# A change to a kernel

A Trainium2 kernel in Tile. Each change is traced through the code before it is run; then its result is given, and at the end why.

## The inputs

The reference program's inputs, by name, type and shape:

~~~text
x: float32 [16, 256, 256]
ctx_1024: float32 [16, 256, 256]
mask_BxS2_bk1: bool [16, 256]
L0_attn_A: float32 [64, 64]
L0_attn_Bm: float32 [256, 64]
L0_attn_W_imp: float32 [256, 64]
L0_attn_W_router: float32 [64, 256]
L0_attn_compress: float32 [64, 256, 128]
L0_attn_K: float32 [8192, 128]
L0_attn_V: float32 [8192, 256]
L0_xattn_Wq: float32 [256, 1024]
L0_xattn_Wkv: float32 [256, 2048]
L0_xattn_Wo: float32 [1024, 256]
L0_xattn_bo: float32 [256]
L0_ffn_controller: float32 [256, 32, 4]
L0_ffn_f1: float32 [256, 32, 4, 32]
L0_ffn_bias: float32 [32, 4, 32]
L0_ffn_f2: float32 [32, 4, 32, 256]
~~~

## The kernel

This version passes the check below. Parts that the changes do not touch are left out, as marked.

~~~python
from contextlib import ExitStack
from functools import partial
import concourse.bass as bass
import concourse.tile as tile
from concourse import mybir
from concourse._compat import with_exitstack
F32 = mybir.dt.float32
FR = mybir.dt.float32r
BF = mybir.dt.bfloat16
U32 = mybir.dt.uint32
U8 = mybir.dt.uint8
AF = mybir.ActivationFunctionType
ALU = mybir.AluOpType
AX = mybir.AxisListType
PSUM = bass.MemoryType.PSUM
DRAM = bass.MemoryType.DRAM
B, S, D, T = 16, 256, 256, 4096
NT = T // 128
R, NC, NK, SD = 128, 64, 8192, 64
H, DH = 16, 64
E5 = 148.4131591025766
EM5 = 0.006737946999085467
@with_exitstack
def decoder(ctx, tc, x, xT, cT, mT, A, AT, BmT, WiT, WrT, comp, KT, V, Wq, Wkv, Wo, bo,
            ctl, f1, fb, f2, ident, tie, bd4, out):
    nc = tc.nc
    vec, act, pool, pe, sp = nc.vector, nc.scalar, nc.gpsimd, nc.tensor, nc.sync
    def mm3(ps, lh, ll, rh, rl, start, stop):
        pe.matmul(ps, lh, rh, start=start, stop=False)
        pe.matmul(ps, lh, rl, start=False, stop=False)
        pe.matmul(ps, ll, rh, start=False, stop=stop)
    cst = ctx.enter_context(tc.tile_pool(name="cst", bufs=1))
    dr = ctx.enter_context(tc.tile_pool(name="dr", bufs=1, space=DRAM))
    idt = cst.tile([128, 128], F32, name="idt")
    sp.dma_start(idt, ident)
    mhalf = cst.tile([128, 1], F32, name="mhalf")
    pool.memset(mhalf, -0.5)
    scd = dr.tile([2, B, 128, 128], F32, name="scd")
    wks = dr.tile([128, 2, 2, 2048], F32, name="wks")
    x1d = [dr.tile([256, D], F32, name=f"x1d{b}") for b in range(B)]
    x1td = [dr.tile([128, 2, S], F32, name=f"x1td{b}") for b in range(B)]
    khd = [dr.tile([2, 64, H, S], F32, name=f"khd{p}") for p in range(B // 2)]
    kld = [dr.tile([2, 128, 8, S], F32, name=f"kld{p}") for p in range(B // 2)]
    vsd = [dr.tile([512, 1024], F32, name=f"vsd{p}") for p in range(B // 2)]
    zd = [dr.tile([2, 4, 256], F32, name=f"zd{m}") for m in range(2 * B)]
    rd = [dr.tile([2048], F32, name=f"rd{m}") for m in range(2 * B)]
    x2d = [dr.tile([256, D], F32, name=f"x2d{b}") for b in range(B)]
    pmd = [dr.tile([128, 256], F32, name=f"pmd{b}") for b in range(B)]
    itd = dr.tile([128, 128, D], F32, name="itd")
    def ln_stats(y, sm):
        st = sm.tile([128, 6], F32, name="ln_st", tag="ln_st")
        vec.bn_stats(st, y)
        mv = sm.tile([128, 2], F32, name="ln_mv", tag="ln_mv")
        vec.bn_aggr(mv, st)
        rs = sm.tile([128, 1], F32, name="ln_rs", tag="ln_rs")
        pool.tensor_scalar(rs, mv[:, 1:2], 1e-5, None, ALU.add)
        pool.tensor_tensor(rs, rs, mhalf, ALU.pow)
        return mv, rs
    def ln_apply(dst, y, st):
        vec.tensor_scalar(dst, y, st[0][:, 0:1], st[1], ALU.subtract, ALU.mult)
    def layernorm(dst, y, sm):
        ln_apply(dst, y, ln_stats(y, sm))
    def split(hdst, ldst, f):
        act.copy(hdst, f)
        pool.tensor_tensor(ldst, f, hdst, ALU.subtract)
    def routing(KTh, KTl, wqh, wql):
        with ExitStack() as es:
            ent = lambda **k: es.enter_context(tc.tile_pool(**k))
# ... lines 69 to 75 left out
            bank = lambda p, tag: p.tile([128, 512], F32, name=tag, tag=tag)
            Tk = p1.tile([128, 2, 2, 64], F32, name="sq")
# ... lines 78 to 80 left out
            bmt = p1.tile([64, 256], F32, name="bmt")
            sp.dma_start(bmt, BmT)
            wr = p1.tile([128, 2, 64], F32, name="wr")
            sp.dma_start(wr, WrT.rearrange("(c p) n -> p c n", p=128))
            xf = p1.tile([128, 2, T], F32, name="xf")
            for g in range(8):
                sp.dma_start(xf[:, :, g * 512:(g + 1) * 512], xT[:, g * 512:(g + 1) * 512].rearrange("(c p) t -> p c t", p=128))
            wit = p1.tile([64, 256], F32, name="wit")
            sp.dma_start(wit, WiT)
            hpm = p1.tile([128, 2, 16, 32], F32, name="hpm")
            pool.memset(hpm, 0.0)
            w2 = p1.tile([128, 32], F32, name="w2")
            pool.memset(w2, 0.0)
            def load_comp(c, cf=None):
                if cf is None:
                    cf = cp.tile([128, 2048], F32, name="cf")
                sp.dma_start(cf, comp[:, c * 2048:(c + 1) * 2048])
                cfs.append(cf)
            cfs = []
            for c in range(16):
                kf = kp.tile([128, 512], F32, name="kf", bufs=4)
# ... lines 102 to 106 left out
            for c in range(4):
                kf = kp.tile([128, 512], F32, name="kf", bufs=4)
# ... lines 109 to 111 left out
            for c in range(8):
                kf = kp.tile([128, 512], F32, name="kf", bufs=4)
                t = kp.tile([128, 2, 512], FR, name="wt", bufs=2)
# ... lines 115 to 119 left out
            for k in range(7):
# ... lines 121 to 124 left out
                t1 = p1.tile([128, 2, 2, 64], F32, name=f"sq{k}")
                vec.tensor_copy(t1, ps[:, 0:256].rearrange("p (x a e) -> p x a e", x=2, a=2))
                sq.append(t1)
            def powers(k0, nm):
                st = p1.tile([128, 16, 64], F32, name=f"st{nm}")
                vec.tensor_copy(st[0:64, 0, :], idt[0:64, 0:64])
                vec.tensor_copy(st[64:128, 0, :], idt[64:128, 64:128])
                for k in range(4):
                    m = 1 << k
                    ps = bank(ps_c, "chain")
                    pe.matmul(ps[:, 0:m * 64], sq[k0 + k][0:64, 1].rearrange("p a e -> p (a e)"),
                              st[0:64, 0:m, :].rearrange("p k e -> p (k e)"), start=True, stop=True)
                    vec.tensor_copy(st[:, m:2 * m, :].rearrange("p k e -> p (k e)"), ps[:, 0:m * 64])
                return st
            pB = powers(4, "b")
            W2 = p1.tile([128, 2, 16, 64], F32, name="W2")
# ... lines 141 to 152 left out
            vS = p1.tile([128, 16, 16], F32, name="vS")
# ... lines 154 to 163 left out
            er = p1.tile([128, NT, 64], F32, name="er")
            mx = p1.tile([128, NT], F32, name="mx")
            for g in range(NT // 8):
# ... lines 167 to 172 left out
                rs = p1.tile([128, 512], F32, name="rs", bufs=2)
# ... lines 174 to 189 left out
            hT = p1.tile([64, 16], F32, name="hT")
# ... lines 191 to 206 left out
            nm = p1.tile([128, 1], F32, name="nm")
            vec.tensor_reduce(nm, ips[:, 0:256], AX.X, ALU.max)
            vec.tensor_scalar(nm, nm, -1.0, None, ALU.mult)
            il = p1.tile([128, 256], F32, name="il")
            ss = p1.tile([128, 1], F32, name="ss")
# ... lines 212 to 221 left out
            for i in range(4):
                for hf in range(2):
                    for j in range(4):
                        b = j * 4 + i
                        pe.matmul(nps[j * 32:(j + 1) * 32, 0:64], hpm[:, hf, b, :], er[:, b * 2 + hf, :],
                                  start=(i == 0 and hf == 0), stop=(i == 3 and hf == 1), tile_position=(0, j * 32))
            load_comp(7, er.rearrange("p t n -> p (t n)"))
            nw = p1.tile([128, 2, 64], F32, name="nw")
            rn = p1.tile([128, 1], F32, name="rn")
            vec.tensor_reduce(rn, nps[:, 0:64], AX.X, ALU.add)
            vec.tensor_scalar(rn, rn, 1e-8, None, ALU.add)
            vec.reciprocal(rn, rn)
            vec.tensor_scalar(nw, nps[:, 0:64].unsqueeze(1).broadcast_to([128, 2, 64]), rn, None, ALU.mult)
            wps = bank(ps_a, "hps")
            pe.transpose(wps[:, 0:128], nw.rearrange("p a n -> p (a n)"), idt)
            for g in range(2):
                r = slice(g * 64, g * 64 + 64)
                vec.tensor_copy(w2[r, g * 16:g * 16 + 16].rearrange("n (j i) -> n j i", i=4),
                                wps[r, 0:128].rearrange("n (j q) -> n j q", j=4)[:, :, 0:4])
            scv = scd.rearrange("c b p r -> (c b) (p r)").rearrange("m (g q n) -> m g q n", q=4, n=512)
            for c in range(8):
                so = xf[:, 0, c * 512:(c + 1) * 512]
                ps = bank(ps_s, "scp")
                for q in range(4):
                    pe.matmul(ps[q * 32:(q + 1) * 32, :], w2, cfs[c][:, q * 512:(q + 1) * 512], start=True, stop=True,
                              tile_position=(0, q * 32))
                if c % 2:
                    act.copy(so, ps)
                else:
                    vec.tensor_copy(so, ps)
                if c % 4 == 3:
                    for q in range(4):
                        sp.dma_start(scv[:, c - 3:c + 1, q, :],
                                     xf[q * 32:(q + 1) * 32, 0, (c - 3) * 512:(c + 1) * 512].rearrange("m (g n) -> m g n", n=512))
    def layer_a(wqh, wql):
        with ExitStack() as es:
            ent = lambda **k: es.enter_context(tc.tile_pool(**k))
            kp = ent(name="a_k", bufs=1, side="right")
            KTh = kp.tile([128, NK], FR, name="KTh")
            KTl = kp.tile([128, NK], FR, name="KTl")
# ... lines 262 to 266 left out
            sm = ent(name="a_sm", bufs=6)
            psS = ent(name="psS", bufs=2, space=PSUM)
            psP = ent(name="psP", bufs=2, space=PSUM)
            psQ = ent(name="psQ", bufs=1, space=PSUM)
            psT = ent(name="psT", bufs=1, space=PSUM)
            def evac_split(ps):
                f = tp.tile([128, 512], F32, name="sf", bufs=4)
                t = tp.tile([128, 2, 512], FR, name="st", bufs=2)
                act.copy(f, ps)
                split(t[:, 0, :], t[:, 1, :], f)
                return t.bitcast(F32)
            cts = [None]
            vw_ = {}
            def load_pair(p):
                cth = tp.tile([128, 2, 512], FR, name="cth")
                ctl_ = tp.tile([128, 2, 512], FR, name="ctl")
                for dc in range(2):
                    f = tp.tile([128, 512], F32, name="sf", bufs=4)
                    sp.dma_start(f, cT[dc * 128:(dc + 1) * 128, p * 512:(p + 1) * 512])
                    split(cth[:, dc, :], ctl_[:, dc, :], f)
                cts[0] = cth, ctl_
            def k_unit(p, c):
                cth, ctl_ = cts[0]
                w = wp.tile([128, 2, 2, 128], FR, name="kw")
                sp.dma_start(w.bitcast(F32), wks[:, :, :, c * 128:(c + 1) * 128])
                ps = psP.tile([128, 512], F32, name="pj")
                for dc in range(2):
                    mm3(ps, w[:, 0, dc, :], w[:, 1, dc, :], cth[:, dc, :], ctl_[:, dc, :], dc == 0, dc == 1)
                t = evac_split(ps).rearrange("q l (b s) -> q l b s", b=2)
                for hp in range(2):
                    sp.dma_start(khd[p][:, :, 2 * c + hp, :].rearrange("b d s -> d b s"), t[hp * 64:(hp + 1) * 64, 0])
                sp.dma_start(kld[p][:, :, c, :].rearrange("b q s -> q b s"), t[:, 1])
            def v_unit(p, c, tt):
                cth, ctl_ = cts[0]
                if tt == 0:
                    vw_[c] = wp.tile([128, 2, 2, 256], FR, name="vw")
                    sp.dma_start(vw_[c].bitcast(F32), wks[:, :, :, 1024 + c * 256:1280 + c * 256])
                w = vw_[c]
                ps = psP.tile([128, 512], F32, name="pj")
                for k in range(2):
                    tk = slice(tt * 256 + k * 128, tt * 256 + k * 128 + 128)
                    for dc in range(2):
                        mm3(ps[:, k * 256:(k + 1) * 256], cth[:, dc, tk], ctl_[:, dc, tk],
                            w[:, 0, dc, :], w[:, 1, dc, :], dc == 0, dc == 1)
                f = tp.tile([128, 512], F32, name="sf", bufs=4)
                act.copy(f, ps)
                sp.dma_start(vsd[p][tt * 256:(tt + 1) * 256, c * 256:(c + 1) * 256].rearrange("(k q) n -> q k n", q=128),
                             f.rearrange("q (k n) -> q k n", k=2))
            def make_q(b):
                xb = tp.tile([128, 2, 256], F32, name="xb")
                sp.dma_start(xb, xT[:, b * 256:(b + 1) * 256].rearrange("(c p) s -> p c s", p=128))
                sc = tp.tile([128, 2, 128], F32, name="sc")
                sp.dma_start(sc, scd[:, b].rearrange("c p r -> p c r"))
                ps = psQ.tile([128, 512], F32, name="pq")
                for dc in range(2):
                    pe.matmul(ps[:, 0:256], sc[:, dc, :], xb[:, dc, :], start=(dc == 0), stop=(dc == 1))
                qh = tp.tile([128, 256], FR, name="qh", bufs=2)
                ql = tp.tile([128, 256], FR, name="ql", bufs=2)
                qf = tp.tile([128, 256], F32, name="qf")
                act.copy(qf, ps[:, 0:256])
                split(qh, ql, qf)
                qs[b] = qh, ql
            sqr = 1.0 / (float(R) ** 0.5)
            qs, s_, g_, y_ = {}, {}, {}, {}
            def score_chunk(n, c):
                qh, ql = qs[n // 2]
                tk = slice((n % 2) * 128, (n % 2) * 128 + 128)
                if c == 0:
                    s_[n] = ssp[n % 2].tile([128, NK], F32, name="s")
                ps = psS.tile([128, 1024], F32, name="ss")
                for k in range(2):
                    o = slice(c * 1024 + k * 512, c * 1024 + k * 512 + 512)
                    mm3(ps[:, k * 512:(k + 1) * 512], qh[:, tk], ql[:, tk], KTh[:, o], KTl[:, o], True, True)
                act.copy(s_[n][:, c * 1024:(c + 1) * 1024], ps)
            def topk_max(n):
                s = s_[n]
                m8 = sm.tile([128, 8], F32, name="m8")
                vec.max(m8, s)
                w = sm.tile([128, 8], F32, name="w")
                nm = sm.tile([128, 1], F32, name="nm")
                vec.tensor_scalar(nm, m8[:, 0:1], -sqr, None, ALU.mult)
                sw = sm.tile([128, 1], F32, name="sw")
                act.activation(w, m8, AF.Exp, bias=nm, scale=sqr, accum_out=sw)
                g_[n] = m8, w, sw
            def topk_index(n):
                m8, w, sw = g_[n]
                i8 = sm.tile([128, 8], U32, name="i8")
                vec.max_index(i8, m8, s_.pop(n))
                vec.reciprocal(sw, sw)
                vec.tensor_scalar(w, w, sw, None, ALU.mult)
                gs = []
                for k in range(8):
                    g = gp.tile([128, D], F32, name="g")
                    pool.indirect_dma_start(out=g, out_offset=None, in_=V,
                                            in_offset=bass.IndirectOffsetOnAxis(ap=i8[:, k:k + 1], axis=0))
                    gs.append(g)
                g_[n] = gs, w
            def load_x(n):
                y_[n] = tp.tile([128, D], F32, name="y", bufs=3)
                sp.dma_start(y_[n], x[n * 128:n * 128 + 128, :])
            def combine(n):
                gs, w = g_.pop(n)
                y = y_[n]
                if n == N - 1:
                    for k in range(8):
                        vec.scalar_tensor_tensor(y, gs[k], w[:, k:k + 1], y, ALU.mult, ALU.add)
                else:
                    for k in range(8):
                        act.activation(gs[k], gs[k], AF.Copy, scale=w[:, k:k + 1])
                        if k:
                            pool.tensor_tensor(gs[0], gs[0], gs[k], ALU.add)
                    vec.tensor_tensor(y, y, gs[0], ALU.add)
                y_[n] = y, ln_stats(y, sm)
            def finish(n):
                b, tt = n // 2, n % 2
                tk = slice(tt * 128, tt * 128 + 128)
                y, st = y_.pop(n)
                ln_apply(y, y, st)
                sp.dma_start(x1d[b][tk, :], y)
                ps = psT.tile([128, 512], F32, name="pt")
                for dc in range(2):
                    pe.transpose(ps[:, dc * 128:(dc + 1) * 128], y[:, dc * 128:(dc + 1) * 128], idt)
                f = tp.tile([128, 2, 128], F32, name="x1f", bufs=2)
                act.copy(f, ps[:, 0:256].rearrange("p (c t) -> p c t", c=2))
                sp.dma_start(x1td[b][:, :, tk], f)
            make_q(0)
            make_q(1)
            for c in range(8):
                score_chunk(0, c)
            N = 2 * B
            for n in range(N + 2):
# ... lines 398 to 422 left out
                if 0 <= n - 1 < N:
                    combine(n - 1)
                if n % 2 == 1 and (n + 1) // 2 + 1 < B:
                    make_q((n + 1) // 2 + 1)
    def layer_b(wqh, wql):
        with ExitStack() as es:
            ent = lambda **k: es.enter_context(tc.tile_pool(**k))
            lp = ent(name="b_l", bufs=4, side="right")
            ep = ent(name="b_e", bufs=4, side="right")
            e1 = ent(name="b_e1", bufs=2)
            cb = ent(name="b_c", bufs=1)
# ... lines 434 to 436 left out
            sm = ent(name="b_sm", bufs=2)
            psE = ent(name="psE", bufs=4, space=PSUM)
            psA = ent(name="psA", bufs=2, space=PSUM)
            psQ = ent(name="psQ", bufs=1, space=PSUM)
            psO = ent(name="psO", bufs=1, space=PSUM)
            mu = cb.tile([128, 2, 16], U8, name="mu")
            sp.dma_start(mu, mT.rearrange("(c p) b -> p c b", p=128))
            ub = cb.tile([128, 2, 16], F32, name="ub")
            vec.tensor_copy(ub, mu)
            vec.tensor_scalar(ub, ub, E5 - EM5, EM5, ALU.mult, ALU.add)
            vts = []
            for k in range(2):
                vts.append(cb.tile([128, 2, 512], F32, name=f"v{k}"))
            on = cb.tile([128, 32], F32, name="on")
            pool.memset(on, 1.0)
            qk, uz_, o_, x1_, z_, x1T, es_ = {}, {}, {}, {}, {}, {}, {}
            def load_batch(b):
                xh = e1.tile([128, 2, 256], FR, name="x1Th")
                xl = e1.tile([128, 2, 256], FR, name="x1Tl")
                xf = e1.tile([128, 2, 256], F32, name="x1Tf", bufs=1)
                sp.dma_start(xf, x1td[b])
                split(xh, xl, xf)
                x1T[b] = xh, xl
            def load_x1(b):
                x1 = e1.tile([128, 2, D], F32, name="x1", bufs=3)
                sp.dma_start(x1, x1d[b].rearrange("(c p) d -> p c d", p=128))
                pool.tensor_tensor(x1, x1, bob.unsqueeze(1).broadcast_to([128, 2, D]), ALU.add)
                x1_[b] = x1
            def load_quarter(i):
                b, g = i // 4, i % 4
                p, k = b // 2, b % 2
                if g == 0:
                    load_batch(b)
                hs = slice(g * 4, g * 4 + 4)
                k1 = lp.tile([128, 4, 256], FR, name="k1")
                k2 = lp.tile([128, 2, 256], FR, name="k2")
                for hf in range(2):
                    sp.dma_start(k1.bitcast(F32)[hf * 64:(hf + 1) * 64], khd[p][k, :, hs, :])
                sp.dma_start(k2.bitcast(F32), kld[p][k, :, g * 2:g * 2 + 2, :])
                q1 = lp.tile([128, 4, 256], FR, name="q1")
                xh, xl = x1T[b]
                ps = psQ.tile([128, 512], F32, name="pq")
                for c in range(2):
                    w = slice((2 * g + c) * 128, (2 * g + c) * 128 + 128)
                    for dc in range(2):
                        mm3(ps[:, c * 256:(c + 1) * 256], wqh[:, dc, w], wql[:, dc, w], xh[:, dc, :], xl[:, dc, :], dc == 0, dc == 1)
                pv = ps.rearrange("p (c s) -> p c s", c=2)
                for hp in range(2):
                    r, o = slice(hp * 64, hp * 64 + 64), slice(64 - hp * 64, 128 - hp * 64)
                    act.copy(q1[r, hp::2, :], pv[r])
                    vec.tensor_tensor(q1[o, hp::2, :], pv[r], q1[r, hp::2, :], ALU.subtract)
                qk[i] = q1, k1, k2
            def load_v(m):
                b, g = m // 2, m % 2
                p, o = b // 2, (b % 2) * 256
                sp.dma_start(vts[m % 2], vsd[p][o:o + 256, g * 512:(g + 1) * 512].rearrange("(c j) n -> j c n", j=128))
            def scores(m, pr):
                b = m // 2
                q1, k1, k2 = qk[2 * m + pr // 2]
                pq = pr % 2
                e = ep.tile([128, 1024], F32, name="e")
                pss = [psE.tile([128, 2, 256], F32, name=f"sps{a}", bufs=2) for a in range(2)]
                for jc in range(2):
                    j = slice(jc * 128, jc * 128 + 128)
                    for hp in range(2):
                        pe.matmul(pss[hp][:, jc, :], k1[:, pq * 2 + hp, j], q1[:, pq * 2 + hp, :], start=True, stop=False)
                    for hp in range(2):
                        hs = slice(hp * 64, hp * 64 + 64)
                        pe.matmul(pss[hp][:, jc, :], k2[hs, pq, j], q1[hs, pq * 2 + hp, :], start=False, stop=True)
                for hp in range(2):
                    act.activation(e.rearrange("p (c a s) -> p a c s", c=2, a=2)[:, hp], pss[hp], AF.Exp, scale=DH ** -0.5)
                for jc in range(2):
                    w = e[:, jc * 512:(jc + 1) * 512]
                    vec.tensor_scalar(w, w, ub[:, jc, b:b + 1], EM5, ALU.min, ALU.max)
                es = ep.tile([128, 512], F32, name="es")
                pool.tensor_tensor(es, e[:, 0:512], e[:, 512:1024], ALU.add)
                return e, es
            def weigh(m, pr, e, es):
                v = vts[m % 2]
                if pr == 0:
                    uz_[m] = up.tile([128, 4, 512], F32, name="uz")
                av = psA.tile([128, 512], F32, name="av")
                for jc in range(2):
                    for hp in range(2):
                        h = pr * 2 + hp
                        pe.matmul(av[hp * 64:(hp + 1) * 64, 0:256], v[:, jc, h * 64:(h + 1) * 64],
                                  e[:, jc * 512 + hp * 256:jc * 512 + hp * 256 + 256], start=(jc == 0), stop=(jc == 1))
                if pr % 2 == 0:
                    es_[m] = es
                    act.copy(uz_[m][:, pr, 0:256], av[:, 0:256])
                else:
                    for q in range(4):
                        pe.matmul(av[q * 32:(q + 1) * 32, 256:512], on, (es_[m], es)[q // 2][:, (q % 2) * 256:(q % 2) * 256 + 256],
                                  start=True, stop=True, tile_position=(0, q * 32))
                    act.copy(uz_[m][:, pr, :], av)
                if pr == 3:
                    for q in range(4):
                        sp.dma_start(zd[m][:, q:q + 1].rearrange("c q n -> q c n"), uz_[m][q * 32:q * 32 + 1, 1::2, 256:512])
            def z_load(m):
                z_[m] = sm.tile([128, 16], F32, name="z")
                sp.dma_start(z_[m], zd[m].rearrange("c q n -> (c q n)").rearrange("(p n) -> p n", p=128))
            def z_inv(m):
                z = z_.pop(m)
                vec.reciprocal(z, z)
                sp.dma_start(rd[m].rearrange("(p n) -> p n", p=128), z)
            def r_load(m):
                z_[m] = op.tile([128, 4, 256], F32, name="rz", bufs=1)
                for hp in range(2):
                    sp.dma_start(z_[m][hp * 64:(hp + 1) * 64],
                                 rd[m].rearrange("(a c h n) -> h a c n", a=1, h=2, n=256)[hp].broadcast_to([64, 4, 256]))
            def norm(m):
                oh = op.tile([128, 4, 256], FR, name="oh", bufs=3)
                ol = op.tile([128, 4, 256], FR, name="ol", bufs=3)
                of = op.tile([128, 4, 256], F32, name="of", bufs=1)
                vec.tensor_tensor(of, uz_.pop(m)[:, :, 0:256], z_.pop(m), ALU.mult)
                split(oh, ol, of)
                o_[m] = oh, ol
            tl_ = {}
            def tail(b, qt):
                x1 = x1_[b]
                halves = [o_[2 * b], o_[2 * b + 1]]
                if qt == 0:
                    tl_[b] = [op.tile([128, 2, 256], FR, name="x2Th", bufs=1), op.tile([128, 2, 256], FR, name="x2Tl", bufs=1)], []
                ts_ = slice(qt * 128, qt * 128 + 128)
                ps = psO.tile([128, 512], F32, name="po")
                for c in range(8):
                    oh, ol = halves[c // 4]
                    mm3(ps[:, 0:256], oh[:, c % 4, ts_], ol[:, c % 4, ts_], woh[:, c, :], wol[:, c, :], c == 0, c == 7)
                y = op.tile([128, D], F32, name="y")
                vec.tensor_tensor(y, ps[:, 0:256], x1[:, qt, :], ALU.add)
                layernorm(y, y, sm)
                tl_[b][1].append(y)
            def tail_t(b, qt):
                x2T, ys = tl_[b]
                y = ys[qt]
                ts_ = slice(qt * 128, qt * 128 + 128)
                sp.dma_start(x2d[b][ts_, :], y)
                pt = psO.tile([128, 512], F32, name="po")
                for dc in range(2):
                    pe.transpose(pt[:, dc * 128:(dc + 1) * 128], y[:, dc * 128:(dc + 1) * 128], idt)
                ptv = pt[:, 0:256].rearrange("p (c t) -> p c t", c=2)
                act.copy(x2T[0][:, :, ts_], ptv)
                vec.tensor_tensor(x2T[1][:, :, ts_], ptv, x2T[0][:, :, ts_], ALU.subtract)
            def tail_r(b):
                x2T, _ = tl_.pop(b)
                ps = psO.tile([128, 512], F32, name="po")
                for dc in range(2):
                    mm3(ps[:, 0:256], cth[:, dc, :], ctl_[:, dc, :], x2T[0][:, dc, :], x2T[1][:, dc, :], dc == 0, dc == 1)
                lg = op.tile([128, 8, 32], F32, name="lg", bufs=1)
                vec.tensor_tensor(lg, ps[:, 0:256].rearrange("p (g t) -> p g t", t=32),
                                  tieb.unsqueeze(1).broadcast_to([128, 8, 32]), ALU.add)
                gm = sm.tile([128, 8], F32, name="gm")
                vec.tensor_reduce(gm, lg, AX.X, ALU.max)
                vec.tensor_tensor(lg, lg, gm.unsqueeze(2).broadcast_to([128, 8, 32]), ALU.is_equal)
                sp.dma_start(pmd[b], lg.rearrange("p g t -> p (g t)"))
            M = 2 * B
            pend = []
# ... lines 594 to 604 left out
            for i in range(4 * M + 14):
                m, pr = i // 4, i % 4
                if i == 3:
                    cth = cw.tile([128, 2, 128], FR, name="cth")
                    ctl_ = cw.tile([128, 2, 128], FR, name="ctl")
                    f = e1.tile([128, 1024], F32, name="e")
                    fv = f[:, 0:256].rearrange("p (c n) -> p c n", c=2)
                    sp.dma_start(fv, ctl.rearrange("(c p) n -> p c n", p=128))
                    act.copy(cth, fv)
                    vec.tensor_tensor(ctl_, fv, cth, ALU.subtract)
                    bob = cw.tile([128, D], F32, name="bob")
                    sp.dma_start(bob, bo.rearrange("(a d) -> a d", a=1).broadcast_to([128, D]))
                    tieb = cw.tile([128, 32], F32, name="tieb")
                    sp.dma_start(tieb, tie.rearrange("(a d) -> a d", a=1).broadcast_to([128, 32]))
                    woh = cw.tile([128, 8, 256], FR, name="woh")
                    wol = cw.tile([128, 8, 256], FR, name="wol")
                    for c in range(2):
                        f = e1.tile([128, 1024], F32, name="e")
                        fv = f.rearrange("p (c n) -> p c n", c=4)
                        sp.dma_start(fv, Wo[c * 512:(c + 1) * 512, :].rearrange("(c p) n -> p c n", p=128))
                        act.copy(woh[:, 4 * c:4 * c + 4, :], fv)
                        vec.tensor_tensor(wol[:, 4 * c:4 * c + 4, :], fv, woh[:, 4 * c:4 * c + 4, :], ALU.subtract)
                if i % 8 == 7 and i // 8 < B:
                    load_x1(i // 8)
# ... lines 629 to 632 left out
                if m < M:
                    pend.append((m, pr) + scores(m, pr))
                if len(pend) > 2 or (m >= M and pend):
                    weigh(*pend.pop(0))
                for j in jobs.pop(i, []):
                    j()
    def layer_f():
        with ExitStack() as es:
            ent = lambda **k: es.enter_context(tc.tile_pool(**k))
            cf = ent(name="f_c", bufs=1)
            dp = ent(name="f_d", bufs=2)
            wk = ent(name="f_w", bufs=2)
            sm = ent(name="f_sm", bufs=3)
            psD = ent(name="psD", bufs=2, space=PSUM)
            psI = ent(name="psI", bufs=2, space=PSUM)
            psN = ent(name="psN", bufs=2, space=PSUM)
            psT = ent(name="psT", bufs=2, space=PSUM)
            m4 = cf.tile([128, 4], F32, name="m4")
            sp.dma_start(m4, bd4)
            fbt = cf.tile([128, 32], F32, name="fbt")
            sp.dma_start(fbt, fb)
            pn = cf.tile([128, NT, 128], BF, name="pn")
            for b in range(B):
                pm = wk.tile([128, 256], F32, name="pm")
                sp.dma_start(pm, pmd[b])
                for tt in range(2):
                    ps = psT.tile([128, 512], F32, name="pt")
                    pe.transpose(ps[:, 0:128], pm[:, tt * 128:(tt + 1) * 128], idt)
                    act.copy(pn[:, b * 2 + tt, :], ps[:, 0:128])
            for hf in range(2):
                dsp = dp.tile([128, 2, 64, 128], F32, name="dsp")
                for t in range(NT):
                    xf = wk.tile([128, D], F32, name="xf", bufs=3)
                    sp.dma_start(xf, x2d[t // 2][(t % 2) * 128:(t % 2) * 128 + 128])
                    xs = wk.tile([128, 2, D], FR, name="xs", bufs=3)
                    act.copy(xs[:, 0], xf)
                    pool.tensor_tensor(xs[:, 1], xf, xs[:, 0], ALU.subtract)
                    bdt = wk.tile([128, 4, 64], FR, name="bdt")
                    vec.tensor_tensor(bdt, pn[:, t, hf * 64:hf * 64 + 64].unsqueeze(1).broadcast_to([128, 4, 64]),
                                      m4.unsqueeze(2).broadcast_to([128, 4, 64]), ALU.mult)
                    ps = psD.tile([128, 2, 256], F32, name="pd")
                    for dc in range(2):
                        for hl in range(2):
                            pe.matmul(ps[:, dc, :], xs[:, hl, dc * 128:(dc + 1) * 128], bdt.rearrange("p g e -> p (g e)"),
                                      start=(hl == 0), stop=(hl == 1))
                    src = ps.rearrange("p c (g e) -> p c e g", g=4)
                    if t % 2 == 0:
                        act.copy(dsp[:, :, :, t * 4:t * 4 + 4], src)
                    else:
                        vec.tensor_copy(dsp[:, :, :, t * 4:t * 4 + 4], src)
                for k in range(16):
                    kb = hf * 16 + k
                    f1t = wk.tile([128, 2, 128], F32, name="f1t", bufs=3)
                    sp.dma_start(f1t, f1[:, kb * 128:(kb + 1) * 128].rearrange("(c p) n -> p c n", p=128))
                    f2f = wk.tile([128, D], F32, name="f2f", bufs=3)
                    sp.dma_start(f2f, f2[kb * 128:(kb + 1) * 128, :])
                    f2h = wk.tile([128, D], FR, name="f2h")
                    f2l = wk.tile([128, D], FR, name="f2l")
                    act.copy(f2h, f2f)
                    pool.tensor_tensor(f2l, f2f, f2h, ALU.subtract)
                    ps = psI.tile([128, 128], F32, name="pi")
                    for e in range(4):
                        for dc in range(2):
                            pe.matmul(ps[e * 32:(e + 1) * 32, :], f1t[:, dc, e * 32:(e + 1) * 32],
                                      dsp[:, dc, k * 4 + e, :], start=(dc == 0), stop=(dc == 1),
                                      tile_position=(0, e * 32))
                    inn = wk.tile([128, 128], F32, name="inn")
                    act.activation(inn, ps, AF.Relu, bias=fbt[:, kb:kb + 1])
                    ih = wk.tile([128, 128], F32, name="ih")
                    vec.tensor_copy(ih.bitcast(FR), inn)
                    il = wk.tile([128, 128], F32, name="il")
                    pool.tensor_tensor(il, inn, ih, ALU.subtract)
                    bh = wk.tile([128, 4, 128], FR, name="bh")
                    bl = wk.tile([128, 4, 128], FR, name="bl")
                    for eng, dst, src in ((vec, bh, ih), (pool, bl, il)):
                        eng.tensor_tensor(dst, src.unsqueeze(1).broadcast_to([128, 4, 128]),
                                          m4.unsqueeze(2).broadcast_to([128, 4, 128]), ALU.mult)
                    it = wk.tile([128, 4, D], F32, name="it")
                    for e2 in range(2):
                        pq = psN.tile([128, 2, 256], F32, name="pn")
                        for e in range(2):
                            mm3(pq[:, e, :], bh[:, e2 * 2 + e, :], bl[:, e2 * 2 + e, :], f2h, f2l, True, True)
                        if e2 == 0:
                            act.copy(it[:, 0:2, :], pq)
                        else:
                            vec.tensor_copy(it[:, 2:4, :], pq)
                    sp.dma_start(itd[:, kb * 4:kb * 4 + 4, :], it)
            for t in range(NT):
                pm = wk.tile([128, 128], F32, name="pm2", bufs=3)
                sp.dma_start(pm, pmd[t // 2][:, (t % 2) * 128:(t % 2) * 128 + 128])
                ii = wk.tile([128, 4, D], F32, name="ii", bufs=3)
                sp.dma_start(ii, itd[t * 4:(t + 1) * 4].rearrange("g e d -> e g d"))
                x2 = wk.tile([128, D], F32, name="x2", bufs=3)
                sp.dma_start(x2, x2d[t // 2][(t % 2) * 128:(t % 2) * 128 + 128, :])
                ps = psT.tile([128, 512], F32, name="pt")
                for g in range(4):
                    pe.matmul(ps[g * 32:(g + 1) * 32, 0:256], pm[:, g * 32:(g + 1) * 32], ii[:, g, :], start=True, stop=True,
                              tile_position=(0, g * 32))
                y = wk.tile([128, D], F32, name="y", bufs=3)
                vec.tensor_tensor(y, ps[:, 0:256], x2, ALU.add)
                layernorm(y, y, sm)
                sp.dma_start(out[t * 128:(t + 1) * 128, :], y)
    with tc.tile_pool(name="wq", bufs=1, side="right") as qp:
        wqh = qp.tile([128, 2, 1024], FR, name="wqh")
        wql = qp.tile([128, 2, 1024], FR, name="wql")
        layer_a(wqh, wql)
        layer_b(wqh, wql)
    layer_f()
def kernel(x, ctx_1024, mask_BxS2_bk1, L0_attn_A, L0_attn_Bm, L0_attn_W_imp, L0_attn_W_router, L0_attn_compress,
           L0_attn_K, L0_attn_V, L0_xattn_Wq, L0_xattn_Wkv, L0_xattn_Wo, L0_xattn_bo, L0_ffn_controller,
           L0_ffn_f1, L0_ffn_bias, L0_ffn_f2):
    import numpy as np
    import concourse.bacc as bacc
    from concourse.bass_utils import run_bass_kernel_spmd
    a = lambda v: np.asarray(v)
    x2 = a(x).reshape(T, D)
    host = {
        "x": x2,
        "xT": x2.T,
        "cT": a(ctx_1024).reshape(T, D).T,
        "mT": a(mask_BxS2_bk1).T,
# ... lines 754 to 765 left out
        "ctl": a(L0_ffn_controller).reshape(D, 128),
        "f1": a(L0_ffn_f1).reshape(D, 4096),
        "fb": a(L0_ffn_bias).reshape(32, 128).T,
        "f2": a(L0_ffn_f2).reshape(4096, D),
        "ident": np.eye(128, dtype=np.float32),
        "tie": np.linspace(0.0, 1e-06, 32, dtype=np.float32),
# ... lines 772 to 775 left out
    for name, v in host.items():
        v = np.ascontiguousarray(v)
        arrays[f"in_{name}_dram"] = v
        args.append(nc.dram_tensor(f"in_{name}_dram", v.shape, mybir.dt.from_np(v.dtype), kind="ExternalInput").ap())
    args.append(nc.dram_tensor("out_0_dram", (T, D), F32, kind="ExternalOutput").ap())
    with tile.TileContext(nc, schedule_with_timeline_sim=True) as tc:
        decoder(tc, *args)
    r = run_bass_kernel_spmd(nc, [arrays], core_ids=[0])
    return r.results[0]["out_0_dram"].reshape(B, S, D)
~~~

## The check

Each version is built for the chip and then run in the instruction-level simulator with its race detector on. The run must end, and the outputs must be finite and agree with the reference within bounds. A version can fail by a data race, a semaphore race, a deadlock, NaN or inf, wrong values, a read of memory that it has not written, or a refusal by the build. The simulator fills memory that was never written with NaN and refuses most reads of bytes that still belong to an earlier tile. Tile gives a tile its slot at its first write; tiles of one tag take their slots in the order in which the code first writes them, while other ready work may be reordered; a deadlock over slots is found when the kernel is built.

## Change 1, to the kernel above

~~~diff
--- before.py
+++ after.py
@@ -639,99 +639,107 @@
     def layer_f():
         with ExitStack() as es:
             ent = lambda **k: es.enter_context(tc.tile_pool(**k))
-            cf = ent(name="f_c", bufs=1)
-            dp = ent(name="f_d", bufs=2)
-            wk = ent(name="f_w", bufs=2)
+            pp = ent(name="f_p", bufs=12, side="right")
+            dp = ent(name="f_d", bufs=2, side="right")
+            wk = ent(name="f_w", bufs=3)
             sm = ent(name="f_sm", bufs=3)
+            dd = ent(name="f_dd", bufs=1)
             psD = ent(name="psD", bufs=2, space=PSUM)
+            psT = ent(name="psT", bufs=2, space=PSUM)
+            psN = ent(name="psN", bufs=2, space=PSUM)
             psI = ent(name="psI", bufs=2, space=PSUM)
-            psN = ent(name="psN", bufs=2, space=PSUM)
-            psT = ent(name="psT", bufs=2, space=PSUM)
-            m4 = cf.tile([128, 4], F32, name="m4")
+            m4 = wk.tile([128, 4], F32, name="m4", bufs=1)
             sp.dma_start(m4, bd4)
-            fbt = cf.tile([128, 32], F32, name="fbt")
+            fbt = wk.tile([128, 32], F32, name="fbt", bufs=1)
             sp.dma_start(fbt, fb)
-            pn = cf.tile([128, NT, 128], BF, name="pn")
-            for b in range(B):
-                pm = wk.tile([128, 256], F32, name="pm")
-                sp.dma_start(pm, pmd[b])
-                for tt in range(2):
-                    ps = psT.tile([128, 512], F32, name="pt")
-                    pe.transpose(ps[:, 0:128], pm[:, tt * 128:(tt + 1) * 128], idt)
-                    act.copy(pn[:, b * 2 + tt, :], ps[:, 0:128])
-            for hf in range(2):
-                dsp = dp.tile([128, 2, 64, 128], F32, name="dsp")
-                for t in range(NT):
-                    xf = wk.tile([128, D], F32, name="xf", bufs=3)
-                    sp.dma_start(xf, x2d[t // 2][(t % 2) * 128:(t % 2) * 128 + 128])
-                    xs = wk.tile([128, 2, D], FR, name="xs", bufs=3)
-                    act.copy(xs[:, 0], xf)
-                    pool.tensor_tensor(xs[:, 1], xf, xs[:, 0], ALU.subtract)
-                    bdt = wk.tile([128, 4, 64], FR, name="bdt")
-                    vec.tensor_tensor(bdt, pn[:, t, hf * 64:hf * 64 + 64].unsqueeze(1).broadcast_to([128, 4, 64]),
-                                      m4.unsqueeze(2).broadcast_to([128, 4, 64]), ALU.mult)
-                    ps = psD.tile([128, 2, 256], F32, name="pd")
+            pm_, x2_, dsp_, dd_ = {}, {}, {}, {}
+            def disp(h, eh, i):
+                t = h * 16 + i
+                b, tk = t // 2, slice((t % 2) * 128, (t % 2) * 128 + 128)
+                if i == 0:
+                    dsp_[h, eh] = dp.tile([128, 2, 64, 64], F32, name="dsp")
+                dsp = dsp_[h, eh]
+                if eh == 0:
+                    if t % 2 == 0:
+                        pm_[b] = pp.tile([128, 256], F32, name="pm")
+                        sp.dma_start(pm_[b], pmd[b])
+                    x2_[t] = wk.tile([128, D], F32, name="x2", bufs=24)
+                    sp.dma_start(x2_[t], x2d[b][tk])
+                xs = wk.tile([128, 2, D], FR, name="xs")
+                act.copy(xs[:, 0], x2_[t])
+                pool.tensor_tensor(xs[:, 1], x2_[t], xs[:, 0], ALU.subtract)
+                er = slice(eh * 64, eh * 64 + 64)
+                pt = psT.tile([128, 512], F32, name="pt")
+                pe.transpose(pt[:, 0:64], pm_[b][er, tk], idt[er, er])
+                bdt = pp.tile([128, 4, 64], FR, name="bdt", bufs=3)
+                vec.tensor_tensor(bdt, pt[:, 0:64].unsqueeze(1).broadcast_to([128, 4, 64]),
+                                  m4.unsqueeze(2).broadcast_to([128, 4, 64]), ALU.mult)
+                ps = psD.tile([128, 2, 256], F32, name="pd")
+                for dc in range(2):
+                    for hl in range(2):
+                        pe.matmul(ps[:, dc, :], xs[:, hl, dc * 128:(dc + 1) * 128], bdt.rearrange("p g e -> p (g e)"),
+                                  start=(hl == 0), stop=(hl == 1))
+                src = ps.rearrange("p c (g e) -> p c e g", g=4)
+                if i % 2 == 0:
+                    act.copy(dsp[:, :, :, i * 4:i * 4 + 4], src)
+                else:
+                    vec.tensor_copy(dsp[:, :, :, i * 4:i * 4 + 4], src)
+            def ffn(h, eh, k):
+                kb = eh * 16 + k
+                dsp = dsp_[h, eh]
+                if kb == 0:
+                    dd_[h] = dd.tile([128, 64, D], F32, name="dd")
+                f1t = wk.tile([128, 2, 128], F32, name="f1t", bufs=4)
+                sp.dma_start(f1t, f1[:, kb * 128:(kb + 1) * 128].rearrange("(c p) n -> p c n", p=128))
+                f2t = wk.tile([128, D], F32, name="f2t", bufs=4)
+                sp.dma_start(f2t, f2[kb * 128:(kb + 1) * 128, :])
+                ps = psI.tile([128, 512], F32, name="pi")
+                for e in range(4):
                     for dc in range(2):
-                        for hl in range(2):
-                            pe.matmul(ps[:, dc, :], xs[:, hl, dc * 128:(dc + 1) * 128], bdt.rearrange("p g e -> p (g e)"),
-                                      start=(hl == 0), stop=(hl == 1))
-                    src = ps.rearrange("p c (g e) -> p c e g", g=4)
-                    if t % 2 == 0:
-                        act.copy(dsp[:, :, :, t * 4:t * 4 + 4], src)
-                    else:
-                        vec.tensor_copy(dsp[:, :, :, t * 4:t * 4 + 4], src)
-                for k in range(16):
-                    kb = hf * 16 + k
-                    f1t = wk.tile([128, 2, 128], F32, name="f1t", bufs=3)
-                    sp.dma_start(f1t, f1[:, kb * 128:(kb + 1) * 128].rearrange("(c p) n -> p c n", p=128))
-                    f2f = wk.tile([128, D], F32, name="f2f", bufs=3)
-                    sp.dma_start(f2f, f2[kb * 128:(kb + 1) * 128, :])
-                    f2h = wk.tile([128, D], FR, name="f2h")
-                    f2l = wk.tile([128, D], FR, name="f2l")
-                    act.copy(f2h, f2f)
-                    pool.tensor_tensor(f2l, f2f, f2h, ALU.subtract)
-                    ps = psI.tile([128, 128], F32, name="pi")
-                    for e in range(4):
-                        for dc in range(2):
-                            pe.matmul(ps[e * 32:(e + 1) * 32, :], f1t[:, dc, e * 32:(e + 1) * 32],
-                                      dsp[:, dc, k * 4 + e, :], start=(dc == 0), stop=(dc == 1),
-                                      tile_position=(0, e * 32))
-                    inn = wk.tile([128, 128], F32, name="inn")
-                    act.activation(inn, ps, AF.Relu, bias=fbt[:, kb:kb + 1])
-                    ih = wk.tile([128, 128], F32, name="ih")
-                    vec.tensor_copy(ih.bitcast(FR), inn)
-                    il = wk.tile([128, 128], F32, name="il")
-                    pool.tensor_tensor(il, inn, ih, ALU.subtract)
-                    bh = wk.tile([128, 4, 128], FR, name="bh")
-                    bl = wk.tile([128, 4, 128], FR, name="bl")
-                    for eng, dst, src in ((vec, bh, ih), (pool, bl, il)):
-                        eng.tensor_tensor(dst, src.unsqueeze(1).broadcast_to([128, 4, 128]),
-                                          m4.unsqueeze(2).broadcast_to([128, 4, 128]), ALU.mult)
-                    it = wk.tile([128, 4, D], F32, name="it")
-                    for e2 in range(2):
-                        pq = psN.tile([128, 2, 256], F32, name="pn")
-                        for e in range(2):
-                            mm3(pq[:, e, :], bh[:, e2 * 2 + e, :], bl[:, e2 * 2 + e, :], f2h, f2l, True, True)
-                        if e2 == 0:
-                            act.copy(it[:, 0:2, :], pq)
-                        else:
-                            vec.tensor_copy(it[:, 2:4, :], pq)
-                    sp.dma_start(itd[:, kb * 4:kb * 4 + 4, :], it)
-            for t in range(NT):
-                pm = wk.tile([128, 128], F32, name="pm2", bufs=3)
-                sp.dma_start(pm, pmd[t // 2][:, (t % 2) * 128:(t % 2) * 128 + 128])
-                ii = wk.tile([128, 4, D], F32, name="ii", bufs=3)
-                sp.dma_start(ii, itd[t * 4:(t + 1) * 4].rearrange("g e d -> e g d"))
-                x2 = wk.tile([128, D], F32, name="x2", bufs=3)
-                sp.dma_start(x2, x2d[t // 2][(t % 2) * 128:(t % 2) * 128 + 128, :])
+                        pe.matmul(ps[e * 32:(e + 1) * 32, 0:64], f1t[:, dc, e * 32:(e + 1) * 32],
+                                  dsp[:, dc, k * 4 + e, :], start=(dc == 0), stop=(dc == 1), tile_position=(0, e * 32))
+                inn = wk.tile([128, 64], F32, name="inn")
+                act.activation(inn, ps[:, 0:64], AF.Relu, bias=fbt[:, kb:kb + 1])
+                bd = wk.tile([128, 4, 64], F32, name="bd")
+                (vec if k % 2 else pool).tensor_tensor(bd, inn.unsqueeze(1).broadcast_to([128, 4, 64]),
+                                                       m4.unsqueeze(2).broadcast_to([128, 4, 64]), ALU.mult)
+                pq = psN.tile([128, 2, D], F32, name="pq")
+                for e2 in range(2):
+                    pe.matmul(pq[:, e2, :], bd[:, e2 * 2:e2 * 2 + 2, :].rearrange("p e g -> p (e g)"), f2t, start=True, stop=True)
+                it = wk.tile([128, 2, D], F32, name="it", bufs=4)
+                if k % 2:
+                    act.copy(it, pq)
+                else:
+                    vec.tensor_copy(it, pq)
+                for e2 in range(2):
+                    sp.dma_start(dd_[h][kb * 4 + e2 * 2:kb * 4 + e2 * 2 + 2], it[:, e2, :])
+            def combine(h, i):
+                t = h * 16 + i
+                b, o = t // 2, (t % 2) * 128
                 ps = psT.tile([128, 512], F32, name="pt")
                 for g in range(4):
-                    pe.matmul(ps[g * 32:(g + 1) * 32, 0:256], pm[:, g * 32:(g + 1) * 32], ii[:, g, :], start=True, stop=True,
-                              tile_position=(0, g * 32))
-                y = wk.tile([128, D], F32, name="y", bufs=3)
-                vec.tensor_tensor(y, ps[:, 0:256], x2, ALU.add)
+                    pe.matmul(ps[g * 32:(g + 1) * 32, 0:256], pm_[b][:, o + g * 32:o + g * 32 + 32], dd_[h][:, i * 4 + g, :],
+                              start=True, stop=True, tile_position=(0, g * 32))
+                y = wk.tile([128, D], F32, name="y")
+                vec.tensor_tensor(y, ps[:, 0:256], x2_[t], ALU.add)
                 layernorm(y, y, sm)
                 sp.dma_start(out[t * 128:(t + 1) * 128, :], y)
+            for eh in range(2):
+                for i in range(16):
+                    disp(0, eh, i)
+            for k in range(16):
+                ffn(0, 0, k)
+            for k in range(16):
+                ffn(0, 1, k)
+                disp(1, 0, k)
+            for k in range(16):
+                combine(0, k)
+                disp(1, 1, k)
+            for eh in range(2):
+                for k in range(16):
+                    ffn(1, eh, k)
+            for k in range(16):
+                combine(1, k)
     with tc.tile_pool(name="wq", bufs=1, side="right") as qp:
         wqh = qp.tile([128, 2, 1024], FR, name="wqh")
         wql = qp.tile([128, 2, 1024], FR, name="wql")
~~~

### Trace

**Step 1. The diff, hunk by hunk.**
- Pools: `cf` goes. `pp` (bufs=12, right) and `dd` (bufs=1) are new, `dp` moves right, and `wk` goes to 3 buffers. The four PSUM pools keep bufs=2 and change order.
- `m4` and `fbt` move to `wk` with bufs=1. The `pn` tile and its preload loop go.
- `disp(h, eh, i)`: tags `dsp` (2 slots), `pm` (12), `x2` (24), `xs` (3), `pt` (2 banks), `bdt` (3), `pd` (2 banks).
- `ffn(h, eh, k)`: tags `f1t`, `f2t`, `pi`, `inn`, `bd`, `pq`, `it`, and an SBUF tile `dd` of [128, 64, 256] in place of DRAM `itd`.
- `combine(h, i)`: tags `pt` and `y`; it reads `pm_`, `dd_` and `x2_`.
- The driver interleaves halves 0 and 1.

**Step 2. Space.** Per partition: `pm` 12 KiB, `bdt` 3, two `dsp` at 2·64·64·4 = 32 KiB make 64, `x2` 24, `xs` 6, `f1t` 4, `f2t` 4, `inn` 0.75, `bd` 3, `it` 8, `y` 3, `dd` 64·256·4 = 64 KiB. The sum is 195.75 KiB, plus under 2 KiB for `idt`, `mhalf`, `m4`, `fbt` and the statistics. The Trainium skill's SBUF page gives about 208 KiB usable, so this fits. PSUM holds 2+2+2+2 = 8 banks, which is exactly all of them.

**Step 3. Dispatch operands.** `pe.transpose(pt[:, 0:64], pm_[b][er, tk], idt[er, er])` takes [64, 128] to [128, 64]. For eh=1 both SBUF operands start at partition 64, and the block of `idt` is again an identity. The result equals the old `pn[:, t, hf*64:...]`, without the BF16 copy of values that are 0 or 1. `bdt` is written as FR by `vec` from one PSUM input and `m4` in SBUF. `ps` groups close one after the other per `dc` in disjoint columns. The view "p c e g" is [128, 2, 64, 4] and lands in `dsp[..., i*4:i*4+4]`; i = 0, 7, 15 give columns 0..3, 28..31, 60..63. All 64 columns are covered.

**Step 4. Are the FFN layouts right?** `f1t[:, dc, e*32:...]` is [128, 32], and `dsp[:, dc, k*4+e, :]` is [128, 64]. With k=15, e=3 the index is 63, in range. The four quadrants each run their own start/stop pair. `inn` and `bd` are SBUF tiles, so the `pool` branch touches no PSUM. `bd` flattens to 128 columns as (e, group), so output row e·64+g of `pq` is expert e, group g. Both `pq` matmuls are single-matmul groups in disjoint halves of one bank. Nothing accumulates after the second start clears bits, so the values stand.

**Step 5. The new SBUF-to-SBUF DMA.** `sp.dma_start(dd_[h][kb*4+e2*2:kb*4+e2*2+2], it[:, e2, :])` has destination [2, 64, 256] and source [128, 256], 32768 elements each. Walked in order, source row e·64+g meets destination partition e, group g. On the destination only dim 0 steps partitions, which is the form the Trainium skill's DMA page requires. The last pair is 31·4+2 = 126..127, in range. Whether the builder accepts unequal shapes with equal counts is not shown by any printed line; this stays a small open risk.

**Step 6. Combine operands.** `pm_[b][:, o+g*32:...]` is [128 experts, 32 tokens], and `dd_[h][:, i*4+g, :]` is [128, 256]. The last group is 15·4+3 = 63. All 128 expert partitions come from kb = 0..31 before `combine` in the code. Values match the old path.

**Step 7. Slots of `dsp` and `dd`.** `dsp[1,0]` is the third tile and takes the slot of `dsp[0,0]`, last read by `ffn(0,0,15)`, which precedes it in the code. `dsp[1,1]` needs `dsp[0,1]`, last read by `ffn(0,1,15)`, again earlier. `dd_[1]` is first written in `ffn(1,0,0)`, after `combine(0,15)`. These close.

**Step 8. Slots of `pm`.** Are 12 enough? Half 0 writes pm_0..pm_7 and `combine(0, k)` still reads them. In the loop `ffn(0,1,k); disp(1,0,k)`, the even k write pm_8 (k=0), pm_9 (k=2), pm_10 (k=4) and pm_11 (k=6): 12 tiles live. At k=8, t = 24 and b = 12, so pm_12 needs the slot of pm_0. The readers of pm_0 are `disp(0,·,0..1)` and `combine(0,0)`, `combine(0,1)`. The combines stand in the following loop, after `disp(1,0,15)`. So pm_12 waits for an instruction later in the code.

**Step 9. Can the scheduler move the combines ahead?** `combine(0,0)` needs `dd_[0]` complete, up to `ffn(0,1,15)`. The ffn tags are not used by `disp`, so the remaining ffn calls can run ahead. `combine(0,0)` then needs a `pt` tile: `ps = psT.tile([128, 512], F32, name="pt")`. That is the pool and tag of `pt = psT.tile([128, 512], F32, name="pt")` in `disp`. Tiles of one tag are first written in code order. The `pt` of `disp(1,0,8)` comes before that of `combine(0,0)`, and its first write is the transpose reading `pm_[12]`.

The chain closes: the load of pm_12 waits for the release of pm_0, which waits for `combine(0,1)`'s matmuls. Those write a `pt` that follows the `pt` of `disp(1,0,8)`, and that transpose waits for the load of pm_12.

**Step 10. Does `x2` repeat it?** x2_0..x2_15 live until their combine's `vec.tensor_tensor(y, ps[:, 0:256], x2_[t], ALU.add)`. x2_16..x2_23 fill slots 17 to 24 at k = 0..7. At k=8, x2_24 needs x2_0, read by `combine(0,0)`, whose `pt` again comes later in the tag. Even if `x2_[24]` blocks only `xs` and `pd`, those tiles and the same tile's pm_12 stall together. In code order, this loop would keep 32 `x2` and 16 `pm` tiles live, against 24 and 12 slots.

**Step 11. Is there an escape through early release?** A slot of `pm` returns only after all its accessors, and `combine(0,0)` and `combine(0,1)` are accessors of pm_0. The second bank of `pt` does not help either, since the limit is the order of first writes, not the count of banks. No timing changes the cycle.

**Step 12. Weighing.** Layouts, PSUM groups, engines and space hold. The slot cycle at `disp(1,0,8)` is certain on every schedule and should be found while the kernel is scheduled. The unequal DMA shapes are only a possible earlier refusal. The forecast is a deadlock over the `pm`/`x2` slots and the shared `pt` tag.

Verdict before the run: it deadlocks (chance of passing: 5 in 100).

### Result

The version deadlocked.

~~~text
DeadlockException: Deadlock detected!
Tile pm_16090 (needed by I-16091, InstDMACopy from kernel.py::665) is waiting for a slot of tag 'pm' (without tag= or offset=, a tile's tag is its name) of pool 'f_p' (bufs=12); all of that tag's slots are held by pm_14895, pm_14927, pm_14959, pm_14991, pm_15023, pm_15055, pm_15087, pm_15119, pm_15770, pm_15850, pm_15930, pm_16010.
Tile x2_16092 (needed by I-16093, InstDMACopy from kernel.py::667) is waiting for a slot of tag 'x2' (without tag= or offset=, a tile's tag is its name) of pool 'f_w' (bufs=24); all of that tag's slots are held by x2_14897, x2_14912, x2_14929, x2_14944, x2_14961, x2_14976, x2_14993, x2_15008, x2_15025, x2_15040, x2_15057, x2_15072, x2_15089, x2_15104, x2_15121, x2_15136, x2_15772, x2_15811, x2_15852, x2_15891, x2_15932, x2_15971, x2_16012, x2_16051.
Tile f1t_16948 (needed by I-16949, InstDMACopy from kernel.py::693) is waiting for a slot of tag 'f1t' (without tag= or offset=, a tile's tag is its name) of pool 'f_w' (bufs=4); all of that tag's slots are held by f1t_16852, f1t_16876, f1t_16900, f1t_16924.
Tile f2t_16950 (needed by I-16951, InstDMACopy from kernel.py::695) is waiting for a slot of tag 'f2t' (without tag= or offset=, a tile's tag is its name) of pool 'f_w' (bufs=4); all of that tag's slots are held by f2t_16854, f2t_16878, f2t_16902, f2t_16926.
If the tiles on a line above must be live at the same time, raise bufs= for their tag or give some of them another tag.
  line 789, in kernel: with tile.TileContext(nc, schedule_with_timeline_sim=True) as tc:
~~~

## Trying a fix

Steps 8 to 10 found this cycle: `pm_16090` and `x2_16092` are the loads of `disp(1, 0, 8)`, with 12 `pm` and 24 `x2` slots held until `combine(0, ...)`, whose `pt` comes later. The repair moves those dispatches behind the combines that free slots, since 16 and 32 buffers would leave SBUF almost full.

~~~diff
--- before.py
+++ after.py
@@ -732,7 +732,10 @@
             for k in range(16):
                 ffn(0, 1, k)
-                disp(1, 0, k)
+                if k < 8:
+                    disp(1, 0, k)
             for k in range(16):
                 combine(0, k)
+                if 1 <= k <= 8:
+                    disp(1, 0, k + 7)
                 disp(1, 1, k)
             for eh in range(2):
~~~

Half 1 now loads four `pm` and eight `x2` tiles before the combines, filling 12 and 24 slots. `disp(1, 0, 8)` follows `combine(0, 1)`, which frees pm_0; `disp(1, 0, 14)` follows `combine(0, 7)`, which frees pm_3. Each later `x2` load also follows enough releases, and `disp(1, 1, 8)` follows `disp(1, 0, 15)`. Space is unchanged. The remaining risk is a fault hidden until the run, such as the reshaping DMA into `dd`; a pass is likely. Chance of passing: 85 in 100.

The patched version passed the check.

The run confirms that the reordered driver ends with correct values; the patched version was not run on a chip. It cures the fault. It gives up overlapping `disp(1, 0, 8..15)` with `ffn(0, 1, k)`. "12 `pm` and 24 `x2` slots held until `combine(0, ...)`" is true only of 8 and 16; the rest wait for `combine(1, ...)`. "Almost full" is wrong too: 207.75 KiB plus `idt` and `fbt` passes 208.

## Why change 1 failed

The rule is the check's: tiles of one tag are first written in code order, and a slot returns only after its tile's last use. The next tile of a tag must therefore not need a release by a reader that itself waits, through data or through the order of another tag, for work that needs that next tile. Before the change, the preload loop copied `pm` into `pn`, and the last loop loaded `pm2` and `x2` afresh, so no such tile outlived its stage.

On a chip. The build stops while the instructions are being ordered, so no program exists and nothing reaches a chip.

The trace in hindsight. Steps 8 to 10 decided it: the counts, the order of `pt`, and the same limit on `x2`. The message confirms both counts; the link through `pt` rests on the stated slot rule, since the message does not name that tag. The doubt left in step 5, the DMA into `dd_[h]` with unequal shapes, is settled by the patched version, which keeps that line and passes the check. None of these steps leaned on left-out lines.

To carry over. When a change interleaves the loads of one half with work on another, count the live tiles of each tag at every trip. At the first trip past `bufs`, check whether the last reader of the oldest tile stands later in the code and must wait for the stalled stage, through data or because its tile follows that stage's in an ordered tag, such as a PSUM tag.
